# A change to a kernel

A Trainium2 kernel in raw Bass. Each change is traced through the code before it is run; then its result is given, and at the end why.

## The inputs

From the reference program:

~~~python
kernel_name = 'mk_hybrid_d1_jaxref_r8_18f616'
~~~

The reference program's inputs, by name, type and shape:

~~~text
L0_attn_a_x: float32 [16, 256, 128]
L0_attn_a_c_attn_w: float32 [384, 128]
L0_attn_a_c_attn_b: float32 [384]
L0_attn_a_q2l_w: float32 [32, 8]
L0_attn_a_q2l_b: float32 [32]
L0_attn_a_kv2l_w: float32 [32, 8]
L0_attn_a_kv2l_b: float32 [32]
L0_attn_a_l2o_w: float32 [8, 32]
L0_attn_a_l2o_b: float32 [8]
L0_attn_a_wqk_w: float32 [32, 32]
L0_attn_a_wqk_b: float32 [32]
L0_attn_a_cproj_w: float32 [128, 128]
L0_attn_a_cproj_b: float32 [128]
L0_attn_b_Wq: float32 [128, 128]
L0_attn_b_bq: float32 [128]
L0_attn_b_Wk: float32 [128, 128]
L0_attn_b_bk: float32 [128]
L0_attn_b_Wv: float32 [128, 128]
L0_attn_b_bv: float32 [128]
L0_attn_b_Wo: float32 [128, 128]
L0_attn_b_bo: float32 [128]
L0_ffn_gate_w: float32 [128, 8]
L0_ffn_gate_b: float32 [8]
L0_ffn_w1: float32 [8, 128, 512]
L0_ffn_b1: float32 [8, 512]
L0_ffn_w2: float32 [8, 512, 128]
L0_ffn_b2: float32 [8, 128]
~~~

## The kernel

This version passes the check below. Parts that the changes do not touch are left out, as marked.

~~~python
from contextlib import ExitStack
import itertools
import numpy as np
import concourse.bass as bass
from concourse import mybir
F32 = mybir.dt.float32
F32R = mybir.dt.float32r
BF16 = mybir.dt.bfloat16
F16 = mybir.dt.float16
I32 = mybir.dt.int32
ALU = mybir.AluOpType
ACT = mybir.ActivationFunctionType
AX = mybir.AxisListType.X
P = 128
B, S, D = 16, 256, 128
T = B * S
NT = T // P
H, HD, L = 16, 8, 32
G = 4
CH = 512
NCH = T // CH
CT = CH // P
UNITS = 8
E, F = 8, 512
FT = F // P
ROWS = 256
RB = ROWS // P
TILES = 2 * T // ROWS + E - 1
BLOCKS = TILES * RB
NH = NT // 2
# ... lines 31 to 38 left out
_COLS = {}
# ... lines 40 to 46 left out
CONST_W = _at
KEPT_W = _COLS["head_mask"][0]
# ... lines 49 to 76 left out
class Order:
    def __init__(self, eng, sem):
        self.eng, self.sem, self.base, self.n = eng, sem, 0, 0
    def did(self, ins):
        self.n += 1
        return ins.then_inc(self.sem, 1)
    def settle(self):
        self.eng.wait_ge(self.sem, self.n + self.base)
    def then(self, ins):
        self.did(ins)
        self.settle()
# ... lines 88 to 94 left out
    def __init__(self, kind, g, c, bank, by_act=("query", "key", "query2", "out_t", "gate_t")):
        self.kind, self.g, self.c, self.bank = kind, g, c, bank
# ... lines 97 to 103 left out
        s.before = last.get(s.bank)
# ... lines 105 to 109 left out
    return {(s.kind, s.g, s.c): s for s in steps}
def extras(units, bank, by_act):
# ... lines 112 to 118 stand in the diff
    def __init__(self):
        self.prologue = [Step(k, g, 0, bank) for k, g, bank in self.FIRST]
        self.project, self.second, self.close = [], [], []
        for unit in range(NCH * UNITS):
# ... lines 123 to 136 left out
def statistics_a(unit):
    c, u = divmod(unit, UNITS)
    if u == 2:
        return c + 2 if c + 2 < NCH else None
    if u == 6:
        return c - 1 if c else None
    return 1 if unit == 0 else None
# ... lines 144 to 152 left out
class Plan:
    FIRST = [("prep", 0, 7), ("query", 0, 6), ("key", 0, 5), ("query", 1, 7), ("key", 1, 6), ("value", 0, 4)]
# ... lines 155 to 162 left out
        self.prologue = [Step(k, g, 0, bank, self.BY_ACT) for k, g, bank in self.FIRST]
        self.early, self.late = [], []
        for unit in range(NCH * UNITS):
# ... lines 166 to 213 left out
def program(nc, x, c_attn_w, c_attn_b, q2l_w, q2l_b, kv2l_w, kv2l_b, l2o_w, l2o_b, wqk_w, wqk_b, cproj_w, cproj_b,
            Wq, bq, Wk, bk, Wv, bv, Wo, bo, gate_w, gate_b, w1, b1, w2, b2, const, out):
    x_tiles = x.rearrange("b s d -> (b s) d").rearrange("(t p) d -> p t d", p=P)
# ... lines 217 to 220 left out
    with ExitStack() as ctx:
        def sb(name, shape, dt=F32, scope=ctx):
            return scope.enter_context(nc.sbuf_tensor(name, shape, dt))
        def sem(name):
            return ctx.enter_context(nc.semaphore(name))
        X = sb("X", [P, NT, D])
        C = sb("C", [P, KEPT_W])
        ident = C[:, _COLS["ident"][0]:_COLS["ident"][1]]
        def con(name, rows=P):
            at, end = _COLS[name]
            return C[0:rows, at:end] if end <= KEPT_W else C_prep[0:rows, at - KEPT_W:end - KEPT_W]
        ident_b = sb("ident_b", [P, P], BF16)
        causal_b = sb("causal_b", [P, P], BF16)
        before_b = sb("before_b", [P, P], BF16)
# ... lines 235 to 237 left out
        gate = sb("gate", [P, E])
        gate_bias = sb("gate_bias", [P, E])
# ... lines 240 to 243 left out
        scratch1 = sb("scratch1", [1, 1])
        scratch2 = sb("scratch2", [1, 1])
# ... lines 246 to 250 left out
        sel_r = sb("sel_r", [P, P], F32R)
        layers = {}
        for name in "ab":
            layers[name] = dict(
                hi=[sb(f"{name}_proj{m}_hi", [P, H * L], F32R) for m in range(2)],
                lo=[sb(f"{name}_proj{m}_lo", [P, H * L], F32R) for m in range(2)],
                v_hi=sb(f"{name}_v_hi", [P, D], F32R), v_lo=sb(f"{name}_v_lo", [P, D], F32R),
                bias=sb(f"{name}_bias", [P, 2, G]), v_bias=sb(f"{name}_v_bias", [P, D]),
                out_w=sb(f"{name}_out_w", [P, D]), out_b=sb(f"{name}_out_b", [P, D]))
        minus_bias = sb("minus_bias", [P, 2, G])
        wqk_blk = sb("wqk_blk", [P, P])
        wqk_bias = sb("wqk_bias", [P, 1])
        b1_cols = sb("b1_cols", [P, E * FT])
        logit = sb("logit", [P, NT, E])
        slot_of = sb("slot_of", [P, 2 * NT], I32)
        lane_no = sb("lane_no", [P, P], F16)
        block_no = sb("block_no", [P, BLOCKS], F16)
        first_hot, second_hot = sb("first_hot", [P, NT, E]), sb("second_hot", [P, NT, E])
        chosen_b = sb("chosen_b", [P, NT, E], BF16)
        rest, work = sb("rest", [P, NH, E]), sb("work", [P, NH, E])
        top = [sb(f"top{k}", [P, NT]) for k in range(3)]
        gap, gap_exp, exp_sum = (sb(name, [P, NT]) for name in ("gap", "gap_exp", "exp_sum"))
        rank = sb("rank", [P, NH + 1, E])
        count = sb("count", [P, 2, E])
        count_i = sb("count_i", [P, 2, E], I32)
        tiles_of, tiles_to, tiles_from = (sb(name, [P, 3, E]) for name in ("tiles_of", "tiles_to", "tiles_from"))
        zeros = sb("zeros", [P, 3 * E])
        jump = sb("jump", [P, 8, E])
        slot_f = sb("slot_f", [P, 2, NT])
# ... lines 280 to 287 stand in the diff
        emap_f = sb("emap_f", [1, TILES, 3 * E])
# ... lines 289 to 296 stand in the diff
            M = sb("M", [P, 2, P], F32, att)
            PT = sb("PT", [P, 2, 2, 3, 2, P], F32, att)
            o_t = sb("o_t", [P, 2, CH], F32, att)
            Y = sb("Y", [P, CT, D], F32, att)
            inv_sum = sb("inv_sum", [P, 2 * H], F32, att)
# ... lines 302 to 319 left out
        with ExitStack() as moe:
            xg = sb("xg", [P, 4, RB, D], F32, moe)
            xg_hi = sb("xg_hi", [P, 2, ROWS], F32R, moe)
            xg_lo = sb("xg_lo", [P, 2, ROWS], F32R, moe)
            w1_hi = sb("w1_hi", [P, 2, F], F32R, moe)
            w1_lo = sb("w1_lo", [P, 2, F], F32R, moe)
# ... lines 326 to 362 stand in the diff
        constant_ready = sem("constant_ready")
        wo_ready = sem("wo_ready")
        pe_prep = sem("pe_prep")
        dve_prep = sem("dve_prep")
        dve_own = sem("dve_own")
        att_sems = {n: {k: sem(f"{n}_{k}") for k in (
            "w_ready", "freed_act", "freed_dve", "hi_ready", "queries_ready", "keys_ready", "s_ready", "max_ready", "mt_ready",
            "st_ready", "exp_done", "masked", "pv_ready", "o_copied", "ln_ready", "var_ready", "rstd_ready", "root_ready", "biased")} for n in "ab"}
        att_sems["a"].update({k: sem(f"a_{k}") for k in (
            "mt_copied", "queries_swapped", "keys_swapped", "straight_ready", "queries_roped", "keys_roped", "key_hi_ready", "query_hi_ready")})
        att_sems["b"].update({k: sem(f"b_{k}") for k in ("aug_ready", "queries_minus")})
        moe_sems = {n: {k: sem(f"m{n}_{k}") for k in (
# ... lines 375 to 377 left out
            *(f"got{k}" for k in range(2 * CT)), "got_used")} for n in "12"}
        kept = {n: [sem(f"kept{h}_{n}") for h in range(2)] for n in "ab"}
# ... lines 380 to 400 stand in the diff
                    sp.wait_ge(m["ln_ready"], nth)
                    sp.dma_start(normed_tiles[:, bass.ds(c * CT, CT), :], xn[:, :, :]).then_inc(kept[n][c // 4], 16)
                for c in range(NCH):
                    keep(c, gate_norm_b(c))
                sp.wait_ge(attended[n], 1)
                sp.dma_start(b2_rows[:, :, :].rearrange("p e d -> p (e d)"), b2.rearrange("e d -> (e d)").partition_broadcast(P)).then_inc(me["bias_ready"], 16)
                for i in range(TILES):
                    r = i % 4
                    sp.wait_ge(me["y_ready"], i + 1)
                    sp.dma_start(rows_out[bass.ds(i * ROWS, ROWS), :].rearrange("(b p) d -> p b d", p=P), y_rows[:, r, :, :]).then_inc(me[f"stored{r}"], 16)
            for c in range(NCH):
                sp.wait_ge(moe_sems["2"]["got_used"], 2 * CT * (c + 1))
                sp.dma_start(out_tiles[:, c * CT:(c + 1) * CT, :], X[:, c * CT:(c + 1) * CT, :]).then_inc(stored, 16)
            sp.wait_ge(stored, 16 * NCH)
        @block.gpsimd
        def _(pool):
            nc.gpsimd.memset(neg_half[:, :], -0.5).then_inc(constant_ready, 1)
            pool.wait_ge(constant_ready, 1)
            def root(m, nth, which=0):
                pool.wait_ge(m["var_ready"], nth)
                nc.gpsimd.tensor_tensor(rstd[:, which, :], var_eps[:, which, :], neg_half[:, :], ALU.pow).then_inc(m["root_ready"], 1)
                pool.wait_ge(m["root_ready"], nth)
                nc.gpsimd.tensor_tensor(shift[:, which, :], neg_mean[:, which, :], rstd[:, which, :], ALU.mult).then_inc(m["rstd_ready"], 1)
# ... lines 424 to 428 left out
            def add_bias(m, w, c, nth):
                pool.wait_ge(m["ln_ready"], nth)
                xs = X[:, c * CT:(c + 1) * CT, :]
                nc.gpsimd.tensor_tensor(xs, xs, w["out_b"][:, :].unsqueeze(1).broadcast_to([P, CT, D]), ALU.add).then_inc(m["biased"], 1)
            def attention_a():
                m, w, plan = att_sems["a"], layers["a"], PlanA()
                two = lambda ap: ap.rearrange("p (b s) -> p b s", b=2)
                turned = [0]
                def start_rope(s):
                    which = 0 if s.kind == "query" else 1
                    pool.wait_ge(m["freed_act"], s.freed)
                    nc.gpsimd.tensor_tensor(two(straight[:, which, :]), two(whole[:, which, :]), con("cos").unsqueeze(1).broadcast_to([P, 2, S]),
                                            ALU.mult).then_inc(m["straight_ready"], 1)
                    turned[0] += 1
                def end_rope(s):
                    which = 0 if s.kind == "query" else 1
                    pool.wait_ge(m["straight_ready"], turned[0])
                    pool.wait_ge(m["keys_swapped" if which else "queries_swapped"], s.stacked)
                    dst = k_w[:, :] if which else q_rope[:, s.g % 2, :]
                    nc.gpsimd.tensor_tensor(dst, straight[:, which, :], swapped[:, which, :],
                                            ALU.add).then_inc(m["keys_roped" if which else "queries_roped"], 1)
# ... lines 450 to 456 stand in the diff
                        end_rope(s)
                        if (s.kind, s.g) == ("key", 0):
# ... lines 459 to 507 left out
            def experts(n):
# ... lines 509 to 526 left out
                                pool.wait_ge(m[f"stored{r}"], 16 * len(range(r, FIRST_DONE, 4)))
                        gather_results(n, *results_at(i))
                if n == "1":
# ... lines 530 to 537 stand in the diff
                nc.gpsimd.tensor_copy(turned_pairs(wo_turned[:, :], p2), pairs(wb[:, 3, :], p2)).then_inc(wo_ready, 1)
                nc.gpsimd.tensor_copy(turned_pairs(cp_turned[:, :], p2), pairs(cp[:, :], p2)).then_inc(wo_ready, 1)
# ... lines 540 to 546 left out
        def _(dve):
# ... lines 548 to 552 left out
            def end_statistics(m, which=0):
# ... lines 554 to 558 left out
                v.tensor_scalar(var_eps[:, which, :].unsqueeze(2), mv[:, which, :, 1:2], EPS, None, ALU.add).then_inc(m["var_ready"], 1)
            def statistics(m, c, which=0):
                tile_statistics(c, range(CT), which)
                end_statistics(m, which)
            own.then(v.memset(v_aug[:, :, :, :, :].rearrange("p a t h l -> p (a t h) l"), 0.0))
            for s2 in range(2):
                column = v_aug[:, :, :, :, 16 * s2 + HD:16 * s2 + HD + 1].rearrange("p a t (p2 s2 j) l -> p (a t) p2 s2 (j l)", p2=2, s2=2)
                for p2 in range(2):
                    own.did(v.memset(column[:, :, p2, s2, :], 1.0))
            own.did(v.memset(ones[:, :], 1.0))
            own.did(v.memset(ones_b[:, :], 1.0))
            own.did(v.memset(zeros[:, :], 0.0))
# ... lines 571 to 576 stand in the diff
            own.did(v.tensor_scalar(lat_b[:, 2:3], lat_b[:, 2:3], float(L) ** -0.5, None, ALU.mult))
            own.settle()
            v.memset(scratch1[:, :], 0.0).then_inc(dve_prep, 1)
            dve.wait_ge(pe_prep, 1)
            v.tensor_copy(m_t[:, :], bank[0][0:HD, 0:HD]).then_inc(dve_prep, 1)
            dve.wait_ge(pe_prep, 2)
            own.then(v.tensor_copy(rep[:, :], bank[1][:, 0:104]))
            mask_h = con("head_mask").unsqueeze(2).broadcast_to([P, H, L])
            for k, lo_ in ((0, 0), (1, L)):
                own.did(v.tensor_tensor(blk[k][:, :, :], rep[:, lo_:lo_ + L].unsqueeze(1).broadcast_to([P, H, L]), mask_h, ALU.mult))
            own.did(v.tensor_tensor(wqk_blk[:, :].rearrange("p (j l) -> p j l", j=G),
                                    rep[:, 2 * L:3 * L].unsqueeze(1).broadcast_to([P, G, L]),
                                    con("group_mask").unsqueeze(2).broadcast_to([P, G, L]), ALU.mult))
# ... lines 590 to 595 stand in the diff
            la, lb = layers["a"], layers["b"]
# ... lines 597 to 638 stand in the diff
                    dve.wait_ge(m["hi_ready"], s.c + 1)
                    v.tensor_tensor(x_lo[:, s.c % 2, :], at, x_hi[:, s.c % 2, :].bitcast(F32), ALU.subtract).then_inc(m["freed_dve"], 1)
                elif s.kind == "value":
                    dve.wait_ge(m["w_ready"], s.made)
                    heads = lambda ap: ap.rearrange("p (p2 s2 j d) -> p p2 s2 j d", p2=2, s2=2, j=G)
                    for p2 in range(2):
                        for s2 in range(2):
                            ins = v.tensor_tensor(
# ... lines 647 to 650 left out
                elif s.kind == "query":
                    dve.wait_ge(m["queries_minus"], s.stacked)
                    v.scalar_tensor_tensor(qs[:, s.c % 2, s.g, :, :].rearrange("p b s -> p (b s)"), at, w["bias"][:, 0, s.g:s.g + 1],
                                           minus[:, 0, :].bitcast(F32), ALU.add, ALU.add).then_inc(m["freed_dve"], 1)
# ... lines 655 to 687 left out
            def pair_max(m, unit, pair):
                dve.wait_ge(m["s_ready"], 2 * unit + pair + 1)
                banks, cols = slice(2 - 2 * pair, 4 - 2 * pair), slice((2 - 2 * pair) * L, (4 - 2 * pair) * L, L)
# ... lines 691 to 791 left out
                own.then(v.tensor_tensor(emap_f[:, 0:EARLY, 0:E], con("block_no", 1)[:, 0:EARLY].unsqueeze(2).broadcast_to([1, EARLY, E]),
                                         tiles_to[0:1, full, :].unsqueeze(1).broadcast_to([1, EARLY, E]), ALU.is_ge))
# ... lines 794 to 799 left out
                own.then(v.tensor_tensor(emap_f[:, at, :], con("block_no", 1)[:, at].unsqueeze(2).broadcast_to([1, n, 3 * E]),
                                         every.unsqueeze(1).broadcast_to([1, n, 3 * E]), ALU.is_ge))
# ... lines 802 to 831 left out
            def close(m, w, plan, n):
# ... lines 833 to 844 left out
                v.memset(scratch1[:, :], 0.0).then_inc(attended[n], 1)
                dve.wait_ge(attended[n], 1)
            def attention_a():
                m, w, plan = att_sems["a"], layers["a"], PlanA()
                def swap(s):
                    which = 0 if s.kind == "query" else 1
                    dve.wait_ge(m["freed_act"], s.freed)
                    own.then(v.stream_shuffle(swapped[:, which, :], whole[:, which, :], [l + 1 - 2 * (l % 2) for l in range(L)]))
                    pair = swapped[:, which, :].rearrange("p (b s) -> p b s", b=2)
                    v.tensor_tensor(pair, pair, con("sin").unsqueeze(1).broadcast_to([P, 2, S]),
                                    ALU.mult).then_inc(m["keys_swapped" if which else "queries_swapped"], 1)
                def query_low(i):
# ... lines 857 to 871 stand in the diff
                        closing(m, w, plan.extra[unit - 1], True)
                    if unit + 1 < NCH * UNITS:
# ... lines 874 to 876 left out
                    if unit + 1 < NCH * UNITS:
                        pair_max(m, unit + 1, 1)
# ... lines 879 to 884 stand in the diff
                    if plan.project[unit]:
                        swap(plan.project[unit])
                    route_first(m, w, moe_sems["1"], plan, unit)
                close(m, w, plan, "a")
            def attention_b():
                m, w, plan = att_sems["b"], layers["b"], Plan()
                def join_max(unit):
                    c, u = divmod(unit, UNITS)
                    dve.wait_ge(m["mt_ready"], unit + 1)
                    v.tensor_tensor(q_aug[:, :, :], PS[:, 0:2, 3 * P:4 * P],
                                    qs[:, c % 2, u % G, u // G, :].bitcast(F32).rearrange("p (b q) -> p b q", b=2), ALU.add).then_inc(m["aug_ready"], 1)
# ... lines 896 to 1003 left out
            def add_expert_rows(n, c, rows, settle=True):
                m = moe_sems[n]
                for k in rows:
# ... lines 1007 to 1011 left out
                    ins = v.scalar_tensor_tensor(xs, got[:, k, :], weight[which][:, bass.ds(t, 1)], xs, ALU.mult, ALU.add)
# ... lines 1013 to 1023 left out
        def _(act):
# ... lines 1025 to 1050 left out
            def attention_a():
                m, w, plan = att_sems["a"], layers["a"], PlanA()
                def step(st):
                    at = bank[st.bank]
                    if st.kind in ("query", "key"):
# ... lines 1056 to 1059 left out
                        s.activation(whole[:, which, :], at, ACT.Identity, bias=w["bias"][:, which, st.g:st.g + 1]).then_inc(m["freed_act"], 1)
                    elif st.kind == "query2":
# ... lines 1062 to 1064 left out
                        s.activation(q_w[:, :], at, ACT.Identity, bias=wqk_bias[:, 0:1]).then_inc(m["freed_act"], 1)
# ... lines 1066 to 1073 left out
                    act.wait_ge(m["mt_ready"], unit + 1)
                    s.activation(max_t[:, :, :], PS[:, 0:2, 3 * P:4 * P], ACT.Copy).then_inc(m["mt_copied"], 1)
# ... lines 1076 to 1082 stand in the diff
                    copy_max(unit)
                    if plan.second[unit]:
# ... lines 1085 to 1144 left out
            def experts(n):
# ... lines 1146 to 1153 left out
                def gelu(i):
# ... lines 1155 to 1160 left out
                        act.wait_ge(m["down_ready"], i - 1)
                    for k in range(FT):
# ... lines 1163 to 1168 stand in the diff
                gelu(0)
                for i in range(TILES):
                    if i + 2 < TILES:
                        turned_high(i + 2)
                    if i + 1 < TILES:
                        gelu(i + 1)
# ... lines 1175 to 1187 stand in the diff
            attention_a()
            experts("1")
# ... lines 1190 to 1192 left out
        def _(pe):
            t_ = nc.tensor
            pe.wait_ge(dve_prep, 1)
            t_.matmul(bank[0][0:HD, 0:HD], kv2l_n[:, :], l2o_t[:, :], start=True, stop=True).then_inc(pe_prep, 1)
            pe.wait_ge(dve_prep, 2)
            for k, (lhs, rhs) in enumerate(((con("rep8", HD), q2l_t), (con("rep8", HD), kv2l_t), (con("rep32", L), wqk_t))):
                t_.matmul(bank[1][:, k * L:(k + 1) * L], lhs, rhs[:, :], start=True, stop=True)
            t_.matmul(bank[1][:, 3 * L:3 * L + HD], con("rep8", HD), m_t[:, :], start=True, stop=True).then_inc(pe_prep, 1)
            pe.wait_ge(dve_prep, 3)
            for k in range(2):
                t_.matmul(bank[k][:, :], cw[:, k, :], blk[k][:, :, :].rearrange("p h l -> p (h l)"), start=True, stop=True).then_inc(pe_prep, 1)
            t_.matmul(bank[4][:, 0:D], cw[:, 2, :], blk_v[:, :, :].rearrange("p h d -> p (h d)"), start=True, stop=True)
            t_.matmul(bank[4][:, D:2 * D], ones[:, :], blk_vb[:, :, :].rearrange("p h d -> p (h d)"), start=True, stop=False)
# ... lines 1206 to 1225 stand in the diff
                return t_.matmul(o, w_hi, x_lo, start=False, stop=True, skip_group_check=True)
            def bank_free(m, s):
                if s.before and s.before.by_act:
                    pe.wait_ge(m["freed_act"], s.before.freed)
                elif s.before:
                    pe.wait_ge(m["freed_dve"], s.before.freed)
# ... lines 1232 to 1243 left out
            def common(m, w, plan, s, nth, batches, moe):
# ... lines 1245 to 1249 left out
                elif s.kind == "value":
                    pe.wait_ge(m["freed_dve"], plan.find("prep", 0, s.c).freed)
                    for t in range(CT):
                        cols = slice(t * P, (t + 1) * P)
                        ins = product(at[:, cols], x_hi[:, s.c % 2, cols], x_lo[:, s.c % 2, cols], w["v_hi"][:, :], w["v_lo"][:, :])
                elif s.kind in ("query", "key"):
                    pe.wait_ge(m["freed_dve"], plan.find("prep", 0, s.c).freed)
                    cols, which = slice(s.g * P, (s.g + 1) * P), 0 if s.kind == "query" else 1
# ... lines 1258 to 1282 left out
            def causal(banks):
                for j in banks:
                    diagonal = bank[j].rearrange("p (a k) -> p a k", k=P)[:, 0:3:2, :]
                    t_.matmul(diagonal, ident_b[:, :], causal_b[:, :].unsqueeze(1).broadcast_to([P, 2, P]), start=True, stop=False,
                              skip_group_check=True)
# ... lines 1288 to 1302 left out
            def attention_a():
# ... lines 1304 to 1310 left out
                        common(m, w, plan, s, norm_b(s.c) if s.kind == "prep" else gate_norm_b(s.c), range(4), moe_sems["1"])
                def phase(unit, pair, next_unit):
                    turned, straight = [(2 * pair + h, 4 + h) for h in range(2)], [(2 - 2 * pair + h, 2 - 2 * pair + h) for h in range(2)]
                    rows = [slice(j * L, (j + 1) * L) for j in range(G)]
                    i, b_ = divmod(unit, 2)
                    i3 = i % 3
                    ni, nb = divmod(next_unit, 2) if next_unit < NCH * UNITS else (None, None)
                    if ni is not None and pair == 0:
                        pe.wait_ge(m["queries_ready"], ni + 1)
                        pe.wait_ge(m["keys_ready"], ni + 1)
                    if unit >= 0 and unit + pair:
                        pe.wait_ge(m["exp_done"], 2 * unit + pair)
                    for term, (q, k, kt, qt) in enumerate(((q_h, k_h, k_h, q_h), (q_l, k_h, k_l, q_h), (q_h, k_l, k_h, q_l))):
                        if ni is not None:
                            for j, at in straight:
                                t_.matmul(bank[at][:, P:3 * P], q[rows[j], ni % 3, nb, P:S], k[rows[j], ni % 3, nb, :], start=False, stop=False, skip_group_check=True)
                        if unit >= 0:
                            for j, at in turned:
                                t_.matmul(bank[at][:, P:3 * P], kt[rows[j], i3, b_, 0:P], qt[rows[j], i3, b_, :], start=(term == 0), stop=False, skip_group_check=True)
                        if ni is not None:
                            for j, at in straight:
                                ins = t_.matmul(bank[at][:, 0:P], q[rows[j], ni % 3, nb, 0:P], k[rows[j], ni % 3, nb, 0:P], start=False, stop=(term == 2), skip_group_check=True)
                            if term == 2:
                                ins.then_inc(m["s_ready"], 1)
                        if unit >= 0:
                            for j, at in turned:
                                t_.matmul(bank[at][:, 0:P], kt[rows[j], i3, b_, P:S], qt[rows[j], i3, b_, P:S], start=False, stop=False, skip_group_check=True)
                    if unit >= 0:
                        pe.wait_ge(m["mt_copied"], unit + 1)
                        for j, at in turned:
                            t_.matmul(bank[at][:, P:3 * P], sel_r[rows[j], :], max_t[rows[j], :, :].rearrange("p b q -> p (b q)"), start=False, stop=False, skip_group_check=True)
                        for j, at in turned:
                            ins = t_.matmul(bank[at][:, 0:P], sel_r[rows[j], :], max_t[rows[j], 1, :], start=False, stop=True, skip_group_check=True)
                        ins.then_inc(m["st_ready"], 1)
                def value_product(unit):
                    i, b_ = divmod(unit, 2)
# ... lines 1347 to 1360 stand in the diff
                    if unit + 1 < end:
                        causal((2, 3))
                    if plan.second[unit]:
                        step(plan.second[unit])
                    phase(unit, 0, unit + 1)
# ... lines 1366 to 1386 left out
                    common(m, w, plan, s, norm_b(s.c) if s.kind == "prep" else gate_norm_b(s.c), (0, 2, 1, 3), moe_sems["2"])
# ... lines 1388 to 1448 left out
            def experts(n):
# ... lines 1450 to 1458 left out
                def up(i):
# ... lines 1460 to 1464 left out
                    for k in range(FT):
                        cols = slice(k * P, (k + 1) * P)
# ... lines 1467 to 1533 left out
~~~

## The check

Each version is built for the chip and then run in the instruction-level simulator with its race detector on. The run must end, and the outputs must be finite and agree with the reference within bounds. A version can fail by a data race, a semaphore race, a deadlock, NaN or inf, wrong values, a read of memory that it has not written, or a refusal by the build. The simulator fills memory that was never written with NaN and refuses most reads of bytes that still belong to an earlier tile.

## Change 1, to the kernel above

~~~diff
--- before.py
+++ after.py
@@ -112,7 +112,7 @@
     return [Step({units[0]: "rank", units[1]: "table"}[unit], 0, 0, bank, by_act) if unit in units else None for unit in range(NCH * UNITS)]
 class PlanA:
     ROUTE = 44
-    FIRST = [("prep", 0, 7), ("query", 0, 6), ("key", 0, 5), ("value", 0, 4), ("query", 1, 7), ("key", 1, 6), ("query2", 0, 5)]
+    FIRST = [("prep", 0, 7), ("query", 0, 6), ("key", 0, 5), ("value", 0, 4), ("query", 1, 7), ("query2", 0, 5), ("key", 1, 6)]
     CLOSE = [("value", 0, 1), ("turn", 1, -1), ("gate_t", 0, -2), ("gate", 0, -2), ("out_t", 0, -1), ("out", 0, -1), ("prep", 0, 2), ("turn", 0, 0)]
     FIRST_CLOSE = [None, None, ("prep", 0, 1), None, ("value", 0, 1), None, ("prep", 0, 2), ("turn", 0, 0)]
     LAST = [("turn", 1, 0, 7), ("gate_t", 0, -1, 0), ("gate", 0, -1, 1), ("out_t", 0, 0, 2), ("out", 0, 0, 3), ("gate_t", 0, 0, 7), ("gate", 0, 0, 0)]
@@ -280,8 +280,6 @@
         block_i = sb("block_i", [P, 2, NT], I32)
         block_f = sb("block_f", [P, 2, NT])
         lane_f = sb("lane_f", [P, 2, NT])
-        lane_hot = sb("lane_hot", [P, 2 * NH, P], F16)
-        block_hot = sb("block_hot", [P, 2 * NH, BLOCKS], F16)
         table1 = sb("table1", [P, FIRST_BLOCKS])
         table2 = sb("table2", [P, 2, BLOCKS])
         source = sb("source", [P, BLOCKS], I32)
@@ -289,8 +287,37 @@
         emap_s = sb("emap_s", [1, 4, TILES])
         expert_of = sb("expert_of", [1, TILES], I32)
         weight = [sb(f"weight{k}", [P, NT]) for k in range(2)]
+        v_aug = sb("v_aug", [P, 2, CT, H, L])
+        with ExitStack() as prep:
+            C_prep = sb("C_prep", [P, CONST_W - KEPT_W], F32, prep)
+            cw = sb("cw", [P, 3, D], F32, prep)
+            cp = sb("cp", [P, D], F32, prep)
+            wb = sb("wb", [P, 4, D], F32, prep)
+            wo_turned = sb("wo_turned", [P, D], F32, prep)
+            cp_turned = sb("cp_turned", [P, D], F32, prep)
+            q2l_t = sb("q2l_t", [HD, L], F32, prep)
+            kv2l_t = sb("kv2l_t", [HD, L], F32, prep)
+            kv2l_n = sb("kv2l_n", [L, HD], F32, prep)
+            l2o_t = sb("l2o_t", [L, HD], F32, prep)
+            wqk_t = sb("wqk_t", [L, L], F32, prep)
+            b3 = sb("b3", [P, 3], F32, prep)
+            lat_b = sb("lat_b", [L, 3], F32, prep)
+            l2o_row = sb("l2o_row", [1, HD], F32, prep)
+            rep = sb("rep", [P, 104], F32, prep)
+            m_t = sb("m_t", [HD, HD], F32, prep)
+            blk = [sb(f"blk{k}", [P, H, L], F32, prep) for k in range(2)]
+            blk_v = sb("blk_v", [P, H, HD], F32, prep)
+            blk_vb = sb("blk_vb", [P, H, HD], F32, prep)
+            kvb_rep = sb("kvb_rep", [L, P], F32, prep)
+            ones = sb("ones", [P, P], F32, prep)
+            pad = [sb(f"pad{k}", [P, H, L], F32, prep) for k in range(2)]
+            bqk = sb("bqk", [HD, 2, H], F32, prep)
+            bqk_all = sb("bqk_all", [P, 2, G, G], F32, prep)
+            bqk_turned = sb("bqk_turned", [P, 2 * H], F32, prep)
+            bias_part = sb("bias_part", [P, 2], F32, prep)
+        lane_hot = sb("lane_hot", [P, 2 * NH, P], F16)
+        block_hot = sb("block_hot", [P, 2 * NH, BLOCKS], F16)
         got = sb("got", [P, 2 * CT, D])
-        v_aug = sb("v_aug", [P, 2, CT, H, L])
         with ExitStack() as att:
             x_hi = sb("x_hi", [P, 2, CH], F32R, att)
             x_lo = sb("x_lo", [P, 2, CH], F32R, att)
@@ -326,37 +353,16 @@
             hid = sb("hid", [P, 2, FT, ROWS], F32, moe)
             b2_rows = sb("b2_rows", [P, E, D], F32, moe)
             y_rows = sb("y_rows", [P, 4, RB, D], F32, moe)
-        with ExitStack() as prep:
-            C_prep = sb("C_prep", [P, CONST_W - KEPT_W], F32, prep)
-            cw = sb("cw", [P, 3, D], F32, prep)
-            cp = sb("cp", [P, D], F32, prep)
-            wb = sb("wb", [P, 4, D], F32, prep)
-            wo_turned = sb("wo_turned", [P, D], F32, prep)
-            cp_turned = sb("cp_turned", [P, D], F32, prep)
-            q2l_t = sb("q2l_t", [HD, L], F32, prep)
-            kv2l_t = sb("kv2l_t", [HD, L], F32, prep)
-            kv2l_n = sb("kv2l_n", [L, HD], F32, prep)
-            l2o_t = sb("l2o_t", [L, HD], F32, prep)
-            wqk_t = sb("wqk_t", [L, L], F32, prep)
-            b3 = sb("b3", [P, 3], F32, prep)
-            lat_b = sb("lat_b", [L, 3], F32, prep)
-            l2o_row = sb("l2o_row", [1, HD], F32, prep)
-            rep = sb("rep", [P, 104], F32, prep)
-            m_t = sb("m_t", [HD, HD], F32, prep)
-            blk = [sb(f"blk{k}", [P, H, L], F32, prep) for k in range(2)]
-            blk_v = sb("blk_v", [P, H, HD], F32, prep)
-            blk_vb = sb("blk_vb", [P, H, HD], F32, prep)
-            kvb_rep = sb("kvb_rep", [L, P], F32, prep)
-            ones = sb("ones", [P, P], F32, prep)
-            pad = [sb(f"pad{k}", [P, H, L], F32, prep) for k in range(2)]
-            bqk = sb("bqk", [HD, 2, H], F32, prep)
-            bqk_all = sb("bqk_all", [P, 2, G, G], F32, prep)
-            bias_part = sb("bias_part", [P, 2], F32, prep)
         PS = ctx.enter_context(nc.psum_tensor("PS", [P, 8, 512], F32))
         bank = [PS[:, k, :] for k in range(8)]
         w_bank = bank[6:8]
         r_bank, h_bank, y_bank = bank[6:8], (bank[0:2], bank[2:4]), bank[4:6]
         first_loaded = sem("first_loaded")
+        weights_loaded = sem("weights_loaded")
+        const_loaded = sem("const_loaded")
+        x1_loaded = sem("x1_loaded")
+        x2_loaded = sem("x2_loaded")
+        b1_loaded = sem("b1_loaded")
         x0_loaded = sem("x0_loaded")
         rest_loaded = sem("rest_loaded")
         experts_loaded = sem("experts_loaded")
@@ -380,21 +386,27 @@
         attended = {n: sem(f"attended_{n}") for n in "ab"}
         stored = sem("stored")
         block = ctx.enter_context(nc.Block())
-        N_FIRST, N_REST = 13, 15
+        N_FIRST, N_WEIGHTS, N_REST = 9, 3, 12
         @block.sync
         def _(sp):
-            firsts = [(C_prep[:, :], const[:, KEPT_W:CONST_W]), (kv2l_n[:, :], kv2l_w), (l2o_t[:, :], l2o_w.rearrange("o l -> l o")),
-                      (q2l_t[:, :], q2l_w.rearrange("l d -> d l")), (kv2l_t[:, :], kv2l_w.rearrange("l d -> d l")),
-                      (wqk_t[:, :], wqk_w.rearrange("o l -> l o")),
-                      *((lat_b[:, k:k + 1], v.rearrange("(l a) -> l a", a=1)) for k, v in enumerate((q2l_b, kv2l_b, wqk_b))),
-                      (cw[:, :, :], c_attn_w.rearrange("(s p) c -> p s c", p=P)), (b3[:, :], c_attn_b.rearrange("(s p) -> p s", p=P)),
-                      (l2o_row[:, :], l2o_b.rearrange("(a o) -> a o", a=1)), (cp[:, :], cproj_w)]
-            assert len(firsts) == N_FIRST
+            small = [(kv2l_n[:, :], kv2l_w), (l2o_t[:, :], l2o_w.rearrange("o l -> l o")),
+                     (q2l_t[:, :], q2l_w.rearrange("l d -> d l")), (kv2l_t[:, :], kv2l_w.rearrange("l d -> d l")),
+                     (wqk_t[:, :], wqk_w.rearrange("o l -> l o")),
+                     *((lat_b[:, k:k + 1], v.rearrange("(l a) -> l a", a=1)) for k, v in enumerate((q2l_b, kv2l_b, wqk_b)))]
             with nc.allow_non_contiguous_dma(reason="small transposed weights"):
-                for dst, src in firsts:
+                for dst, src in small:
                     sp.dma_start(dst, src).then_inc(first_loaded, 16)
+                sp.dma_start(l2o_row[:, :], l2o_b.rearrange("(a o) -> a o", a=1)).then_inc(weights_loaded, 16)
+                sp.dma_start(b3[:, :], c_attn_b.rearrange("(s p) -> p s", p=P)).then_inc(weights_loaded, 16)
+            for dst, src in ((cp[:, :], cproj_w), (layers["a"]["out_b"][:, :], cproj_b.partition_broadcast(P)),
+                             (layers["b"]["out_b"][:, :], bo.partition_broadcast(P)), (layers["b"]["v_bias"][:, :], bv.partition_broadcast(P))):
+                sp.dma_start(dst, src).then_inc(rest_loaded, 16)
+            sp.dma_start(X[:, CT:2 * CT, :], x_tiles[:, CT:2 * CT, :]).then_inc(x1_loaded, 16)
+            sp.dma_start(X[:, 2 * CT:NT, :], x_tiles[:, 2 * CT:NT, :]).then_inc(x2_loaded, 16)
             sp.dma_start(W1[:, :].rearrange("p (e f) -> p e f", e=E), w1.rearrange("e d f -> d e f")).then_inc(experts_loaded, 16)
             sp.dma_start(W2[:, :].rearrange("p (e k d) -> p e k d", e=E, k=FT), w2.rearrange("e (k p) d -> p e k d", p=P)).then_inc(experts_loaded, 16)
+            with nc.allow_non_contiguous_dma(reason="biases as columns"):
+                sp.dma_start(b1_cols[:, :].rearrange("p (e k) -> p e k", e=E), b1.rearrange("e (k p) -> p e k", p=P)).then_inc(b1_loaded, 16)
             for n, e_ in (("a", "1"), ("b", "2")):
                 m, me = att_sems[n], moe_sems[e_]
                 def keep(c, nth):
@@ -450,7 +462,6 @@
                 def key_low(i):
                     pool.wait_ge(m["key_hi_ready"], i + 1)
                     nc.gpsimd.tensor_tensor(k_l[:, i % 3, :, :], two(k_w[:, :]), k_h[:, i % 3, :, :].bitcast(F32), ALU.subtract).then_inc(m["keys_ready"], 1)
-                root(m, 1)
                 for s in plan.prologue:
                     if s.kind in ("query", "key"):
                         start_rope(s)
@@ -530,8 +541,9 @@
                     root(att_sems["b"], 1)
                 for r in range(4):
                     pool.wait_ge(m[f"stored{r}"], 16 * len(range(r, TILES, 4)))
+            root(att_sems["a"], 1)
+            pool.wait_ge(const_loaded, 16)
             pool.wait_ge(rest_loaded, 16 * N_REST)
-            pool.wait_ge(first_loaded, 16 * N_FIRST)
             pairs = lambda ap, p2: ap.rearrange("p (a s j d) -> p a s j d", a=2, j=G, s=2)[:, p2, :, :, :]
             turned_pairs = lambda ap, p2: ap.rearrange("p (a j s d) -> p a s j d", a=2, j=G, s=2)[:, p2, :, :, :]
             for p2 in range(2):
@@ -571,6 +583,8 @@
             for k in range(2):
                 own.did(v.memset(pad[k][:, :, :], 0.0))
             own.settle()
+            dve.wait_ge(x0_loaded, 16)
+            statistics(att_sems["a"], 0)
             dve.wait_ge(first_loaded, 16 * N_FIRST)
             own.did(v.tensor_scalar(kvb_rep[:, :], ones[0:L, :], lat_b[:, 1:2], None, ALU.mult))
             own.did(v.tensor_scalar(wqk_t[:, :], wqk_t[:, :], float(L) ** -0.5, None, ALU.mult))
@@ -590,6 +604,7 @@
             own.did(v.tensor_tensor(blk_v[:, :, :], rep[:, 96:104].unsqueeze(1).broadcast_to([P, H, HD]),
                                     con("head_mask").unsqueeze(2).broadcast_to([P, H, HD]), ALU.mult))
             own.settle()
+            dve.wait_ge(weights_loaded, 16 * N_WEIGHTS)
             own.did(v.tensor_scalar(blk_vb[:, :, :], blk_v[:, :, :], b3[:, 2:3], None, ALU.mult))
             own.settle()
             v.memset(scratch1[:, :], 0.0).then_inc(dve_prep, 1)
@@ -597,42 +612,50 @@
             def halves(hi, lo_, src):
                 own.then(v.tensor_copy(hi, src))
                 own.did(v.tensor_tensor(lo_, src, hi.bitcast(F32), ALU.subtract))
-            dve.wait_ge(x0_loaded, 16)
-            statistics(att_sems["a"], 0)
             for k in range(2):
                 dve.wait_ge(pe_prep, 3 + k)
                 halves(la["hi"][k][:, :], la["lo"][k][:, :], bank[k][:, :])
             dve.wait_ge(pe_prep, 5)
             halves(la["v_hi"][:, :], la["v_lo"][:, :], bank[4][:, 0:D])
             own.did(v.tensor_copy(la["v_bias"][:, :], bank[4][:, D:2 * D]))
-            dve.wait_ge(rest_loaded, 16 * N_REST)
-            for dst, src in ((ident_b, "ident"), (causal_b, "causal"), (before_b, "before"), (sel_r, "sel"), (lane_no, "lane_no"), (block_no, "block_no")):
+            dve.wait_ge(const_loaded, 16)
+            for dst, src in ((ident_b, "ident"), (causal_b, "causal"), (sel_r, "sel")):
                 own.did(v.tensor_copy(dst[:, :], con(src)))
-            dve.wait_ge(pe_prep, 6)
-            own.did(v.tensor_copy(la["out_w"][:, :], bank[6][:, 0:D]))
-            own.did(v.tensor_copy(lb["out_w"][:, :], bank[6][:, D:2 * D]))
-            for copy in range(3):
-                cols = slice(copy * HD, (copy + 1) * HD)
-                own.did(v.tensor_scalar(pad[0][:, :, cols], bank[7][:, 0:D].rearrange("p (h d) -> p h d", h=H), float(HD) ** -0.5, None, ALU.mult))
-                own.did(v.tensor_copy(pad[1][:, :, cols], bank[7][:, D:2 * D].rearrange("p (h d) -> p h d", h=H)))
-            own.settle()
-            halves(lb["v_hi"][:, :], lb["v_lo"][:, :], bank[7][:, 2 * D:3 * D])
-            for k in range(2):
-                halves(lb["hi"][k][:, :], lb["lo"][k][:, :], pad[k][:, :, :].rearrange("p h l -> p (h l)"))
-            dve.wait_ge(pe_prep, 7)
-            own.then(v.tensor_copy(bias_part[:, :], bank[5][:, 2 * G:2 * G + 2]))
-            own.did(v.tensor_tensor(la["bias"][:, :, :], bank[5][:, 0:2 * G].rearrange("p (m g) -> p m g", m=2),
-                                    bias_part[:, :].unsqueeze(2).broadcast_to([P, 2, G]), ALU.add))
-            own.did(v.tensor_copy(wqk_bias[:, :], bank[5][:, 2 * G + 2:2 * G + 3]))
-            own.then(v.tensor_tensor(bqk_all[:, :, :, :].rearrange("p m g j -> p (m g) j"), bank[5][:, 32:32 + 2 * H].rearrange("p (m j) -> p m j", j=G),
-                                     con("group_mask").unsqueeze(1).broadcast_to([P, 2 * G, G]), ALU.mult))
-            own.then(v.tensor_reduce(lb["bias"][:, :, :], bqk_all[:, :, :, :], AX, ALU.add))
-            own.did(v.tensor_scalar(lb["bias"][:, 0, :], lb["bias"][:, 0, :], float(HD) ** -0.5, None, ALU.mult))
-            own.then(v.tensor_scalar(lb["bias"][:, 1, :], lb["bias"][:, 1, :], con("one24"), None, ALU.add))
-            for k in range(2):
-                own.did(v.tensor_scalar(minus_bias[:, k, :], lb["bias"][:, k, :], con("stack")[:, k:k + 1], None, ALU.mult))
-            own.settle()
-            v.memset(scratch1[:, :], 0.0).then_inc(dve_prep, 1)
+            own.then(v.memset(M[:, :, :], 0.0))
+            def columns_a():
+                dve.wait_ge(pe_prep, 6)
+                own.then(v.tensor_copy(bias_part[:, :], bank[5][:, 2 * G:2 * G + 2]))
+                own.did(v.tensor_tensor(la["bias"][:, :, :], bank[5][:, 0:2 * G].rearrange("p (m g) -> p m g", m=2),
+                                        bias_part[:, :].unsqueeze(2).broadcast_to([P, 2, G]), ALU.add))
+                own.did(v.tensor_copy(wqk_bias[:, :], bank[5][:, 2 * G + 2:2 * G + 3]))
+                own.settle()
+                v.memset(scratch1[:, :], 0.0).then_inc(dve_prep, 1)
+            def weights_b():
+                dve.wait_ge(rest_loaded, 16 * N_REST)
+                dve.wait_ge(pe_prep, 7)
+                own.did(v.tensor_copy(la["out_w"][:, :], bank[2][:, 0:D]))
+                own.did(v.tensor_copy(lb["out_w"][:, :], bank[2][:, D:2 * D]))
+                for copy in range(3):
+                    cols = slice(copy * HD, (copy + 1) * HD)
+                    own.did(v.tensor_scalar(pad[0][:, :, cols], bank[2][:, 2 * D:3 * D].rearrange("p (h d) -> p h d", h=H), float(HD) ** -0.5, None, ALU.mult))
+                    own.did(v.tensor_copy(pad[1][:, :, cols], bank[2][:, 3 * D:4 * D].rearrange("p (h d) -> p h d", h=H)))
+                own.did(v.tensor_copy(bqk_turned[:, :], bank[3][:, D:D + 2 * H]))
+                halves(lb["v_hi"][:, :], lb["v_lo"][:, :], bank[3][:, 0:D])
+                own.settle()
+                v.memset(scratch2[:, :], 0.0).then_inc(dve_prep, 1)
+            def halves_b():
+                for k in range(2):
+                    halves(lb["hi"][k][:, :], lb["lo"][k][:, :], pad[k][:, :, :].rearrange("p h l -> p (h l)"))
+                own.then(v.tensor_tensor(bqk_all[:, :, :, :].rearrange("p m g j -> p (m g) j"), bqk_turned[:, :].rearrange("p (m j) -> p m j", j=G),
+                                         con("group_mask").unsqueeze(1).broadcast_to([P, 2 * G, G]), ALU.mult))
+                own.then(v.tensor_reduce(lb["bias"][:, :, :], bqk_all[:, :, :, :], AX, ALU.add))
+                own.did(v.tensor_scalar(lb["bias"][:, 0, :], lb["bias"][:, 0, :], float(HD) ** -0.5, None, ALU.mult))
+                own.then(v.tensor_scalar(lb["bias"][:, 1, :], lb["bias"][:, 1, :], con("one24"), None, ALU.add))
+                for k in range(2):
+                    own.did(v.tensor_scalar(minus_bias[:, k, :], lb["bias"][:, k, :], con("stack")[:, k:k + 1], None, ALU.mult))
+                for dst, src in ((before_b, "before"), (lane_no, "lane_no"), (block_no, "block_no")):
+                    own.did(v.tensor_copy(dst[:, :], con(src)))
+                own.settle()
             def closing(m, w, s, pairs_first):
                 at = bank[s.bank]
                 if s.kind == "prep":
@@ -857,15 +880,19 @@
                     dve.wait_ge(m["query_hi_ready"], i + 1)
                     v.tensor_tensor(q_l[:, i % 3, :, :].rearrange("p b s -> p (b s)"), q_w[:, :],
                                     q_h[:, i % 3, :, :].rearrange("p b s -> p (b s)").bitcast(F32), ALU.subtract).then_inc(m["queries_ready"], 1)
-                own.then(v.memset(M[:, :, :], 0.0))
-                for s in plan.prologue:
-                    if s.kind in ("query", "key"):
-                        swap(s)
-                    elif s.kind in ("prep", "value"):
-                        closing(m, w, s, True)
+                prep_, query0, key0, value0, query1, _, key1 = plan.prologue
+                closing(m, w, prep_, True)
+                columns_a()
+                weights_b()
+                swap(query0)
+                swap(key0)
+                closing(m, w, value0, True)
                 query_low(0)
+                swap(query1)
                 pair_max(m, 0, 0)
                 pair_max(m, 0, 1)
+                swap(key1)
+                halves_b()
                 for unit in range(NCH * UNITS):
                     c, u = divmod(unit, UNITS)
                     if unit and plan.extra[unit - 1]:
@@ -879,6 +906,10 @@
                     if plan.close[unit]:
                         closing(m, w, plan.close[unit], True)
                     if statistics_a(unit) is not None:
+                        if statistics_a(unit) == 1 and unit == 0:
+                            dve.wait_ge(x1_loaded, 16)
+                        if statistics_a(unit) == 2 and c == 0:
+                            dve.wait_ge(x2_loaded, 16)
                         if statistics_a(unit) < c:
                             dve.wait_ge(m["freed_dve"], plan.find("out", 0, c - 1).freed)
                         statistics(m, statistics_a(unit))
@@ -1076,7 +1107,7 @@
                 normal("a", 0, 1, 0)
                 for st in plan.prologue:
                     step(st)
-                    if (st.kind, st.g) == ("key", 0):
+                    if st.kind == "query2":
                         key_high(0)
                 for unit in range(NCH * UNITS):
                     c, u = divmod(unit, UNITS)
@@ -1163,6 +1194,7 @@
                         ins = s.activation(hid[:, r % 2, k, :], h_bank[r % 2][k // 2][:, k % 2 * ROWS:(k % 2 + 1) * ROWS], ACT.Gelu,
                                            bias=b1_cols[:, bass.ds(e * FT + k, 1)])
                     ins.then_inc(m["gelu_ready"], 1)
+                act.wait_ge(b1_loaded, 16)
                 act.wait_ge(m["slots_ready"], 1)
                 turned_high(0)
                 turned_high(1)
@@ -1175,13 +1207,13 @@
                     if n == "1" and i == TILES - 3:
                         normal("b", 0, 1, 0)
             act.dma_start(X[:, 0:CT, :], x_tiles[:, 0:CT, :]).then_inc(x0_loaded, 16)
-            rest = [(C[:, :], const[:, 0:KEPT_W]), *((wb[:, k, :], w) for k, w in enumerate((Wq, Wk, Wv, Wo))),
+            act.dma_start(C_prep[:, :], const[:, KEPT_W:CONST_W]).then_inc(first_loaded, 16)
+            act.dma_start(cw[:, :, :], c_attn_w.rearrange("(s p) c -> p s c", p=P)).then_inc(weights_loaded, 16)
+            act.dma_start(C[:, :], const[:, 0:KEPT_W]).then_inc(const_loaded, 16)
+            rest = [*((wb[:, k, :], w) for k, w in enumerate((Wq, Wk, Wv, Wo))),
                     *((bqk[:, k, :], v.rearrange("(h d) -> d h", d=HD)) for k, v in enumerate((bq, bk))),
-                    (layers["a"]["out_b"][:, :], cproj_b.partition_broadcast(P)), (layers["b"]["out_b"][:, :], bo.partition_broadcast(P)),
-                    (layers["b"]["v_bias"][:, :], bv.partition_broadcast(P)), (gate_bias[:, :], gate_b.partition_broadcast(P)),
-                    (gate[:, :], gate_w), (X[:, CT:2 * CT, :], x_tiles[:, CT:2 * CT, :]), (X[:, 2 * CT:NT, :], x_tiles[:, 2 * CT:NT, :]),
-                    (b1_cols[:, :].rearrange("p (e k) -> p e k", e=E), b1.rearrange("e (k p) -> p e k", p=P))]
-            assert len(rest) == N_REST
+                    (gate_bias[:, :], gate_b.partition_broadcast(P)), (gate[:, :], gate_w)]
+            assert len(rest) + 4 == N_REST
             with nc.allow_non_contiguous_dma(reason="biases as columns"):
                 for dst, src in rest:
                     act.dma_start(dst, src).then_inc(rest_loaded, 16)
@@ -1206,20 +1238,21 @@
             t_.matmul(bank[4][:, D:2 * D], kvb_rep[:, :], l2o_t[:, :].unsqueeze(1).broadcast_to([L, H, HD]), start=False, stop=False)
             ins = t_.matmul(bank[4][:, D:2 * D], ones[0:1, :], l2o_row[:, :].unsqueeze(1).broadcast_to([1, H, HD]), start=False, stop=True)
             ins.then_inc(pe_prep, 1)
-            pe.wait_ge(rest_loaded, 16 * N_REST)
-            pe.wait_ge(wo_ready, 4)
-            for dst, src in ((bank[6][:, 0:D], cp_turned[:, :]), (bank[6][:, D:2 * D], wo_turned[:, :]), (bank[7][:, 0:D], wb[:, 0, :]),
-                             (bank[7][:, D:2 * D], wb[:, 1, :]), (bank[7][:, 2 * D:3 * D], wb[:, 2, :])):
-                ins = t_.transpose(dst, src, ident)
-            ins.then_inc(pe_prep, 1)
             for k in range(2):
                 for g in range(G):
                     t_.matmul(bank[5][:, k * G + g:k * G + g + 1], blk[k][:, g * G:(g + 1) * G, :].rearrange("p h l -> p (h l)"), b3[:, k:k + 1],
                               start=True, stop=True)
+            pe.wait_ge(const_loaded, 16)
             for k in range(3):
-                t_.matmul(bank[5][:, 2 * G + k:2 * G + k + 1], con("rep32", L), lat_b[:, k:k + 1], start=True, stop=True)
-            t_.matmul(bank[5][:, 32:32 + 2 * H], con("stack8", HD), bqk[:, :, :].rearrange("p m h -> p (m h)"), start=True, stop=True).then_inc(pe_prep, 1)
-            pe.wait_ge(dve_prep, 4)
+                ins = t_.matmul(bank[5][:, 2 * G + k:2 * G + k + 1], con("rep32", L), lat_b[:, k:k + 1], start=True, stop=True)
+            ins.then_inc(pe_prep, 1)
+            def turn_weights_b():
+                pe.wait_ge(rest_loaded, 16 * N_REST)
+                pe.wait_ge(wo_ready, 4)
+                for dst, src in ((bank[2][:, 0:D], cp_turned[:, :]), (bank[2][:, D:2 * D], wo_turned[:, :]), (bank[2][:, 2 * D:3 * D], wb[:, 0, :]),
+                                 (bank[2][:, 3 * D:4 * D], wb[:, 1, :]), (bank[3][:, 0:D], wb[:, 2, :])):
+                    t_.transpose(dst, src, ident)
+                t_.matmul(bank[3][:, D:D + 2 * H], con("stack8", HD), bqk[:, :, :].rearrange("p m h -> p (m h)"), start=True, stop=True).then_inc(pe_prep, 1)
             def product(o, w_hi, w_lo, x_hi, x_lo, start=True):
                 t_.matmul(o, w_hi, x_hi, start=start, stop=False, skip_group_check=True)
                 t_.matmul(o, w_lo, x_hi, start=False, stop=False, skip_group_check=True)
@@ -1347,14 +1380,18 @@
                     weighted(m, unit, i % G, b_, b_ * S)
                 for s in plan.prologue:
                     step(s)
+                    if s.kind == "prep":
+                        turn_weights_b()
+                        pe.wait_ge(dve_prep, 4)
+                pe.wait_ge(dve_prep, 5)
+                causal(range(4))
+                phase(-1, 0, 0)
+                phase(-1, 1, 0)
                 for s in plan.prologue[-4:]:
                     if s.by_act:
                         pe.wait_ge(m["freed_act"], s.freed)
                     else:
                         pe.wait_ge(m["freed_dve"], s.freed)
-                causal(range(4))
-                phase(-1, 0, 0)
-                phase(-1, 1, 0)
                 end = NCH * UNITS
                 for unit in range(end):
                     turn_max(m, unit)
~~~

### Trace

1. Hunks in order.
- `PlanA.FIRST`: query2 (bank 5) now precedes key 1 (bank 6).
- `lane_hot` and `block_hot` move below a new prep scope. `v_aug` moves above it. The prep scope moves from after moe to before `lane_hot`, and gains `bqk_turned`.
- New semaphores `weights_loaded`, `const_loaded`, `x1_loaded`, `x2_loaded`, `b1_loaded`.
- SP/ACT loads regrouped: N_FIRST 9, N_WEIGHTS 3, N_REST 12.
- Pool `root` leaves `attention_a` and runs before its rest waits.
- DVE statistics run early. Preparation is split into `columns_a`, `weights_b`, `halves_b`, the first two after prologue prep and the last just before the unit loop. New x1/x2 waits are added.
- ACT: `key_high(0)` after query2, plus a `b1_loaded` wait.
- PE: bank 5 columns first, then `turn_weights_b` (banks 2, 3) after step prep. `causal` and `phase(-1, ...)` precede the prologue waits.

2. DMA counts. `small` has 5 + 3 = 8 entries on `first_loaded`, and C_prep on ACT makes 9. `weights_loaded`: `l2o_row`, `b3`, `cw` = 3. `rest_loaded`: SP 4, ACT 4 + 2 + 2 = 8, together 12. Every wait asks for the full total (144, 48, 192), so the partial-count hazard of two DMAs sharing one semaphore does not arise. `X[:, 0:CT]`, C, x1, x2 and b1 each have their own semaphore, waited at 16.

3. PE/DVE preparation counts. PE increments `pe_prep`: 1 (bank 0), 2 (bank 1), 3 and 4 (banks 0, 1), 5 (bank 4), 6 (bank 5 columns), 7 (end of `turn_weights_b`). DVE waits 1, 2, 3, 4, 5, then 6 in `columns_a` and 7 in `weights_b`. `dve_prep`: 1, 2, 3 as before, 4 in `columns_a`, 5 in `weights_b`. PE waits 4 after step prep and 5 before `causal`. No cycle: prep's closing needs ACT's `hi_ready` after PE's prep step, and PE's `turn_weights_b` needs only loads and `wo_ready` from Pool. Pool's earlier `root` needs `var_ready`, produced by DVE before its first prep wait.

4. PSUM banks. Key 0 writes bank 5 after `dve_prep` 4, which follows the bank 5 reads. Value 0 writes bank 4, whose reads precede `columns_a`. Banks 2 and 3 are rewritten by `causal` after `dve_prep` 5, set after `own.settle()`. Banks 0 and 1 were read by `halves` earlier on DVE. These close at `pe.wait_ge(dve_prep, 5)`.

5. Rope order. DVE unpacks seven names: prep, query0, key0, value0, query1, `_`, key1, matching FIRST. `query_low(0)` needs the high half of query2, which needs query 0 roped; `swap(query0)` is already issued. Pool's `key_low(0)` waits for `key_high(0)`, now after ACT's query2. ACT's query1 and query2 do not need key 0's low half. No cycle is visible, though some ACT and Pool lines are left out.

6. Is any prep tensor still live while attention writes the same bytes? Previously the whole of prep ended (`dve_prep` 4) before PE's attention. Now `weights_b` and `halves_b` use `pad`, `bqk_turned` and `bqk_all` inside the prologue. Scoped tensors are released at scope exit, so `lane_hot` starts where prep started.

Bytes per partition from that start: `lane_hot` 32·128·2 = 8192. BLOCKS = 39·2 = 78, so `block_hot` is 32·78·2 = 4992. `got` is 8·128·4 = 4096. Sum 17280. `x_hi` comes next, first in the att scope, with `x_hi[:, 0, :]` at 17280–19328.

7. Prep tensors after C_prep. `cw` 1536, `cp` 512, `wb` 2048, `wo_turned` 512, `cp_turned` 512: 5120. Small weights 128+128+32+32+128: 5568. `b3`, `lat_b`, `l2o_row` 12+12+32: 5624. `rep` 416, `m_t` 32: 6072. `blk` 4096: 10168. `blk_v`, `blk_vb`, `kvb_rep`, `ones` 2048: 12216. `pad` 4096: 16312. `bqk` 128, `bqk_all` 128, `bqk_turned` 128, `bias_part` 8: 16704.

8. How large is C_prep? Its columns are left out, but a lower bound follows from use. `head_mask` is broadcast to H, 16 columns, and by `KEPT_W = _COLS["head_mask"][0]` it starts C_prep. `group_mask` is 4 wide. `rep8` and `rep32` are stationary operands producing 128 partitions, 128 columns each. In the old code all were read after `first_loaded` only, while C arrived under `rest_loaded`, so they lie in C_prep. That is at least 276 columns, 1104 bytes.

9. Positions with that minimum: `pad[1]` ends at 17416, `bqk` 17416–17544, `bqk_all` to 17672, `bqk_turned` to 17800, `bias_part` to 17808. All pass 17280 and lie in `x_hi[:, 0, :]`. Alignment or a wider C_prep pushes more of `pad[1]` in. The buffer total therefore does not protect them.

10. Timing of the clash. DVE runs `closing(m, w, prep_, True)`, which waits `hi_ready` 1, so `x_hi[:, 0, :]` is already written. `columns_a` then writes `bias_part`, over a piece of it. After that `dve_prep` reaches 4 and PE passes `pe.wait_ge(dve_prep, 4)` into query 0, which multiplies by the x_hi/x_lo of chunk 0. Meanwhile DVE's `weights_b` writes `pad[1]` and `bqk_turned`. PE waits for `dve_prep` 5 only after all prologue steps, so nothing orders those writes with query 0's reads of `x_hi`.

11. A second pair: `bqk` is a DMA destination under `rest_loaded`. PE waits for it only in `turn_weights_b`, after prep is issued. The printed lines show no `rest_loaded` wait on ACT before it fills `x_hi`. The exact ACT lines are left out, so this pair is only possible.

12. Could the overlap be harmless by value? No: `halves_b` also needs `pad[1]` intact, and PE needs `x_hi` intact for query, key and value of chunk 0. Even on a lucky schedule, `bias_part` has replaced `x_hi` columns.

13. Other moves. The `M` memset before the prologue lands after `x_hi` and `x_lo`, 8192 bytes past 17280, at 25472. Prep would need a C_prep above 8 KiB to reach it; its width is not printed. `lane_hot`, `block_hot` and `got` are routing and expert buffers, used later than `halves_b`.

14. Weighing. Counts, banks and the reordered rope close. The moved prep scope is longer than the 17280 bytes put over it, while its tail is written in the prologue beside PE's reads of `x_hi`. The forecast is a data race in SBUF between DVE's `weights_b` writes and PE's query 0 reads; wrong values rank second. The remaining doubt is allocator placement and the unseen column table.

Verdict before the run: it fails with a data race (chance of passing: 14 in 100).

### Result

The version failed with a data race.

~~~text
RaceCondition: Single-core race (core 0)
WRITE(pad0) without proper synchronization with prior op READ(x_hi) which is PE instruction #33, but this WRITE is only synchronized with PE instructions through #32.
Prior Instruction I-13504 :  PE Matmult wait:S[a_freed_dve]>=1 out=[dt.float32@PS_set+3072:[[4096, 128], [1, 512]]] in=[dt.float32r@x_hi_set:[[1024, 128], [1, 512]], dt.float32r@a_proj0_hi_set:[[512, 128], [1, 128]]] start_tensor_calc=True stop_tensor_calc=False tile_size=(128, 128) tile_position=(0, 0) 
Current Instruction I-2547 : DVE TensorScalarPtr out=[dt.float32@pad0_set:[[512, 128], [32, 16], [1, 8]]] in=[dt.float32@PS_set+1280:[[4096, 128], [1, 128]], 0.3535533905932738] op0=AluOpType.mult reverse0=False op1=AluOpType.bypass reverse1=False apply_transpose=False is_tensor_scalar_addr=False is_scalar_tensor_tensor=False is_tensor_tensor_scan=False negate_second_output=False  update:S[dve_own]++1
~~~

## Trying a fix

Step 10 found this fault. The message's `WRITE(pad0)` is `weights_b` reading bank 2 (`PS_set+1280`); its `READ(x_hi)` is query 0 in bank 6 (`PS_set+3072`). Since `pad[0]` overlaps, `C_prep` exceeds step 8's minimum. Late-used prep tensors must lie below `x_hi`.

~~~diff
--- before.py
+++ after.py
@@ -291,4 +291,9 @@
         with ExitStack() as prep:
             C_prep = sb("C_prep", [P, CONST_W - KEPT_W], F32, prep)
+            pad = [sb(f"pad{k}", [P, H, L], F32, prep) for k in range(2)]
+            bqk = sb("bqk", [HD, 2, H], F32, prep)
+            bqk_all = sb("bqk_all", [P, 2, G, G], F32, prep)
+            bqk_turned = sb("bqk_turned", [P, 2 * H], F32, prep)
+            bias_part = sb("bias_part", [P, 2], F32, prep)
             cw = sb("cw", [P, 3, D], F32, prep)
             cp = sb("cp", [P, D], F32, prep)
@@ -311,9 +316,4 @@
             kvb_rep = sb("kvb_rep", [L, P], F32, prep)
             ones = sb("ones", [P, P], F32, prep)
-            pad = [sb(f"pad{k}", [P, H, L], F32, prep) for k in range(2)]
-            bqk = sb("bqk", [HD, 2, H], F32, prep)
-            bqk_all = sb("bqk_all", [P, 2, G, G], F32, prep)
-            bqk_turned = sb("bqk_turned", [P, 2 * H], F32, prep)
-            bias_part = sb("bias_part", [P, 2], F32, prep)
         lane_hot = sb("lane_hot", [P, 2 * NH, P], F16)
         block_hot = sb("block_hot", [P, 2 * NH, BLOCKS], F16)
~~~

The overlap of `pad[0]` with `x_hi[:, 0, :]` puts `C_prep` under 7112 bytes. In the new order everything through `cp_turned` ends 9608 bytes after `C_prep`, below 17280. The tail, from `q2l_t` to `ones`, may still meet `x_hi`, but its last readers precede PE's prep step, which `x_hi` needs. The total stays the same apart from alignment. The remaining risk is a second race or a semaphore fault in the reordered prologue, behind the first message. Chance of passing: 77 in 100.

The patched version passed the check.

The run confirms that the new order inside `prep` passes the check; it was not run on a chip. The patch cures the fault by layout and adds no wait, so the early query 0 beside `weights_b` stays and nothing is given up. With plain packing the tail does overlap `x_hi`. That this is safe rests partly on left-out ACT lines. No other printed place needs mending.

## Why change 1 failed

Bytes reused by a later tensor need an order between the old tensor's last access and the new one's use. Before the change `dve_prep` 4 closed all preparation, so `weights_b` work was over before PE's attention. Now it comes before `weights_b`. By the skill's architecture page, engines run in parallel and synchronise only through semaphores, so a chip could corrupt `x_hi`; `x_hi` could equally overwrite zeros set in `pad` (not run).

The trace in hindsight. The forecast was right, and steps 6, 10 and 14 reached the cause. The sums 17280 and 16704 recount correctly. Step 9 counts correctly for its minimum width, but its "All pass 17280 and lie in `x_hi[:, 0, :]`" does not carry over to the real layout. The reported write needs `C_prep` above 3112 bytes, so with plain packing `bqk`, `bqk_all`, `bqk_turned` and `bias_part` start past 19328. Step 10 is therefore false in "`columns_a` then writes `bias_part`, over a piece of it", and it names `pad[1]` where the reported write is to the other half of the pair. Step 12 is false in "`bias_part` has replaced `x_hi` columns". Steps 8 and 9 rested on the left-out column table. Step 11 rested on left-out ACT lines; its `bqk` pair misses chunk 0, and in the patched version `bqk` lies below `x_hi`. The first run settles that a tensor written late reaches `x_hi`.

To carry over. When a scoped group of SBUF tensors is moved or its last uses are postponed, add up the sizes to find which later tensors share its bytes, and check that the first use of each is ordered after the last access of every tensor of the group that it overlaps.
